# A change to a kernel

A Trainium2 kernel in raw Bass. Each change is traced through the code before it is run; then its result is given, and at the end why.

## The inputs

From the reference program:

~~~python
kernel_name = 'mk_cond_resid_d4_seqx_r4_03d825'
~~~

The reference program's inputs, by name, type and shape:

~~~text
x: float32 [64, 64, 512]
itok_B_1_198: int32 [64]
itok_B_0_7: int32 [64]
itok_B_0_6: int32 [64]
itok_B_0_3: int32 [64]
L0_cond_weights: float32 [200, 64, 64]
L1_cond_weights: float32 [8, 64, 64]
L2_cond_W: float32 [512, 512]
L2_cond_A: float32 [8, 16, 512]
L2_cond_Bm: float32 [8, 512, 16]
L2_cond_scalings: float32 [8]
L3_cond_W_base: float32 [512, 512]
L3_cond_Wt: float32 [512, 512]
L3_cond_A: float32 [4, 16, 512]
L3_cond_B_w: float32 [4, 512, 16]
L3_cond_Wp: float32 [512, 512]
L3_cond_scaling: float32 [4]
~~~

## The kernel

This version passes the check below. Parts that the changes do not touch are left out, as marked.

~~~python
from contextlib import ExitStack
import concourse.bass as bass
from concourse import mybir
F32 = mybir.dt.float32
F32R = mybir.dt.float32r
I32 = mybir.dt.int32
ALU = mybir.AluOpType
ACT = mybir.ActivationFunctionType
ET = mybir.EngineType
NP = 32
KC = 4
NX = 4
NS = 4
NTA = 4
NV = 8
NM = 4
NY = 4
NO = 3
NU = 2
QB = 4
A3T, A2T, B2T, B3T, A2N = 0, 256, 768, 1280, 1536
WA_COLS = 2048
ID, MB, AM, SC2, SC3 = 0, 128, 130, 138, 139
CC_COLS = 140
def build(nc, xT, wa, cc, w2, wbt, wt, wpt, w0t, w1, ivec, ireg, icon, out):
    vd = nc.dram_tensor("v_table", (384, 512), F32).ap()
    with ExitStack() as ctx:
        def sb(name, shape, dt=F32):
            return ctx.enter_context(nc.sbuf_tensor(name, shape, dt))
        X = sb("X", [128, NX, 2, KC, 128])
        XS = sb("XS", [128, NS, KC, 256], F32R)
        FH = sb("FH", [128, KC, 512], F32R)
        FL = sb("FL", [128, KC, 512], F32R)
        TA2 = sb("TA2", [128, 8, 8, 16], F32R)
        TA3 = sb("TA3", [128, 8, 4, 8, 16], F32R)
        TAP = sb("TAP", [128, NTA, 8, 64], F32R)
        VP = sb("VP", [128, NV, 512], F32R)
        G3S = VP[:, :, :].rearrange("p (k h) n -> p k h n", h=2)
        W0G = sb("W0G", [128, 2 * QB, 64])
        BD0 = sb("BD0", [128, 2 * QB, 128])
        BD1 = sb("BD1", [128, 2 * QB, 128])
        W1I = sb("W1I", [128, 8, 64])
        MS = sb("MS", [128, NM, 2, 128], F32R)
        YS = sb("YS", [128, NY, 2, 512], F32R)
        W2S = YS
        OUT = sb("OUT", [128, NO, 2, 512])
        WPT = OUT[:, 0:2, :, :].rearrange("p a b n -> p (a b) n")
        B2S = sb("B2S", [128, KC, 2, 128], F32R)
        CU = sb("CU", [128, NU, 256])
        DU = sb("DU", [128, NU, 256])
        UU = sb("UU", [128, NU, 128])
        US = sb("US", [128, NU, 2, 128], F32R)
        WA = sb("WA", [128, WA_COLS])
        CC = sb("CC", [128, CC_COLS])
        W2 = sb("W2", [128, KC, 512])
        G3 = sb("G3", [128, KC, 512])
        WT = sb("WT", [128, KC, 512])
        W1R = sb("W1R", [128, 8, 64])
        PT = sb("PT", [128, KC, 64])
        BASE = sb("BASE", [128, KC, 64])
        AMS = sb("AMS", [128, 8])
        BDM = sb("BDM", [128, 8, 64])
        T3 = sb("T3", [128, 2, 512])
        V2S = sb("V2S", [128, 2, 512], F32R)
        V3S = sb("V3S", [64, 2, 512], F32R)
        IV = sb("IV", [128, 64], I32)
        IC = sb("IC", [128, 2], I32)
        IX = sb("IX", [128, 64], I32)
        IR = sb("IR", [1, 192], I32)
        bank = {n: ctx.enter_context(nc.psum_tensor(n, [128, 512], F32))
                for n in ("Y0", "Y1", "Z0", "Z1", "U0", "U1", "M0", "M1")}
        PTB, BASEB, BPB = bank["U0"], bank["U0"], bank["M0"]
        V3B, V2B = bank["U1"], bank["M1"]
        A3B = [bank[n] for n in ("M0", "M1", "U1", "Z0")]
        FB = [bank[n] for n in ("Y0", "Y1", "Z0", "Z1")]
        def sem(name):
            return ctx.enter_context(nc.semaphore(name))
# ... lines 78 to 80 left out
        s_in = {n: sem(f"s_{n}") for n in ("ix", "cc", "wa", "wt", "wpt", "w1")}
# ... lines 82 to 88 left out
        def step(e, name, fn):
            steps[e].append(fn)
            place[e][name] = len(steps[e])
        def after(eng, e, *name):
            eng.wait_ge(done[e], place[e][name])
        def prod(eng, o, pairs):
            for n, (l, r) in enumerate(pairs):
                last = eng.matmul(o, l, r, start=(n == 0), stop=(n == len(pairs) - 1))
            return last
        def twice(ap, n=64):
            return ap.rearrange("p (o n) -> p o n", o=1).broadcast_to([128, 2, n])
        def wa_k(at, n, k):
            return WA[:, at + n * k:at + n * (k + 1)]
        def pe_f(k):
            def f(eng):
                after(eng, "dve", "w2l", k)
                after(eng, "pool", "g3l", k)
                for c in range(KC):
                    t = slice(128 * c, 128 * c + 128)
                    for n, (l, r) in enumerate(((0, 0), (0, 1), (1, 0))):
                        last = eng.matmul(FB[c][:, :], W2S[:, k, l, t], G3S[:, k, r, :],
                                          start=(k == 0 and n == 0), stop=(k == KC - 1 and n == 2))
                return last
            return f
        def pe_v2(eng):
# ... lines 114 to 116 left out
        def pe_pt(eng):
            eng.wait_ge(s_in["wt"], 16)
            for c in range(KC):
                last = prod(eng, PTB[:, 128 * c:128 * c + 128],
                            [(WT[:, k, 128 * c:128 * c + 128], twice(wa_k(A3T, 64, k))) for k in range(KC)])
            return last
        def pe_v3(eng):
            eng.wait_ge(s_in["wpt"], 16)
            return prod(eng, V3B[0:64, :], [(wa_k(B3T, 64, k), WPT[:, k, :]) for k in range(KC)])
        def pe_bp(eng):
            after(eng, "act", "pt")
            return prod(eng, BPB[:, 0:128], [(wa_k(B2T, 128, k), twice(PT[:, k, :])) for k in range(KC)])
# ... lines 129 to 132 left out
            return last
        def pe_a3(k):
            def f(eng):
                after(eng, "dve", "bdm")
                if k == 1:
                    after(eng, "dve", "v2l")
                if k == 2:
                    after(eng, "dve", "v3l")
                if k == 3:
                    after(eng, "dve", "fl", 2)
                return eng.matmul(A3B[k][:, :], WA[:, A2N + 128 * k:A2N + 128 * k + 128],
                                  BDM[:, :, :].rearrange("p a n -> p (a n)"), start=True, stop=True)
            return f
        def pe_m(i):
            def f(eng):
                after(eng, "pool", "bd", i // QB)
                if i < 2:
                    after(eng, "dve", "t3", i)
                else:
                    after(eng, "dve", "ml", i - 2)
                s = i % (2 * QB)
                return eng.matmul(bank[f"M{i % 2}"][:, 0:128], BD0[:, s, :], BD1[:, s, :], start=True, stop=True)
            return f
        def pe_lr1(i):
            def f(eng):
                after(eng, "dve", "xl", i)
# ... lines 159 to 169 left out
        def pe_main(i):
            def f(eng):
                after(eng, "dve", "xl", i)
                if i < 2:
                    after(eng, "dve", "fl", 3)
                else:
                    after(eng, "dve", "yl", i - 2)
                o, s = bank[f"Y{i % 2}"][:, :], i % NS
                for k in range(KC):
                    hi, lo = XS[:, s, k, 0:128], XS[:, s, k, 128:256]
                    eng.matmul(o, hi, FH[:, k, :], start=(k == 0), stop=False)
                    eng.matmul(o, hi, FL[:, k, :], start=False, stop=False)
                    last = eng.matmul(o, lo, FH[:, k, :], start=False, stop=False)
                return last
            return f
        def pe_lr2(i):
            def f(eng):
                o = bank[f"Y{i % 2}"][:, :]
                after(eng, "dve", "ul", i)
                eng.wait_ge(s_v[i % NV], 16 * (i // NV + 1))
                eng.matmul(o, US[:, i % NU, 0, :], VP[:, i % NV, :], start=False, stop=False)
                return eng.matmul(o, US[:, i % NU, 1, :], VP[:, i % NV, :], start=False, stop=True)
            return f
        def pe_left(i):
            def f(eng):
                after(eng, "dve", "yl", i)
                after(eng, "dve", "ml", i)
                if i == 0:
                    after(eng, "dve", "t3", 3)
                if i >= 2:
                    after(eng, "act", "out", i - 2)
                m, y = MS[:, i % NM, :, :], YS[:, i % NY, :, :]
                return prod(eng, bank[f"Z{i % 2}"][:, :],
                            [(m[:, 0, :], y[:, 0, :]), (m[:, 0, :], y[:, 1, :]), (m[:, 1, :], y[:, 0, :])])
            return f
        def act_copy(out_, in_, *waits):
            def f(eng):
                for w in waits:
                    w(eng)
                return eng.activation(out_, in_, ACT.Copy)
            return f
        def w_step(e, *name):
            return lambda eng: after(eng, e, *name)
        def w_sem(s, v):
            return lambda eng: eng.wait_ge(s, v)
        def act_vh(dst, src, scale, *waits):
            def f(eng):
                for w in waits:
                    w(eng)
                return eng.activation(dst, src, ACT.Copy, scale=scale)
            return f
        def act_xh(i):
            def f(eng):
                g = i // 2
                eng.wait_ge(s_x[g % NX], 16 * (g // NX + 1))
                if i >= NS:
                    after(eng, "pe", "main", i - NS)
                    after(eng, "pe", "lr1", i - NS)
                return eng.activation(XS[:, i % NS, :, 0:128], X[:, g % NX, i % 2, :, :], ACT.Copy)
            return f
        def act_cu(i):
            def f(eng):
                after(eng, "pe", "lr1", i)
                if i >= NU:
                    after(eng, "dve", "du", i - NU)
                u = bank[f"U{i % 2}"]
                eng.activation(CU[0:64, i % NU, :], u[64:128, 0:256], ACT.Copy)
                return eng.activation(CU[64:128, i % NU, :], u[0:64, 0:256], ACT.Copy)
            return f
        def act_uh(i):
            def f(eng):
                after(eng, "dve", "uu", i)
                if i >= NU:
                    after(eng, "pe", "lr2", i - NU)
                for b in range(2):
                    c = slice(64 * b, 64 * b + 64)
                    last = eng.activation(US[:, i % NU, 0, c], UU[:, i % NU, c], ACT.Copy,
                                          scale=CC[:, MB + b:MB + b + 1])
                return last
            return f
        def act_mh(i):
            def f(eng):
                after(eng, "pe", "m", i)
                if i >= NM:
                    after(eng, "pe", "left", i - NM)
                return eng.activation(MS[:, i % NM, 0, :], bank[f"M{i % 2}"][:, 0:128], ACT.Copy)
            return f
        def act_yh(i):
            def f(eng):
                after(eng, "pe", "lr2", i)
                if i >= NY:
                    after(eng, "pe", "left", i - NY)
                return eng.activation(YS[:, i % NY, 0, :], bank[f"Y{i % 2}"][:, :], ACT.Copy)
            return f
        def act_out(i):
            def f(eng):
                g = i // 2
                after(eng, "pe", "left", i)
                if g >= NO:
                    eng.wait_ge(s_o[g % NO], 16 * (g // NO))
                return eng.activation(OUT[:, g % NO, i % 2, :], bank[f"Z{i % 2}"][:, :], ACT.Copy)
            return f
        def f32(ap):
            return ap.bitcast(F32)
        def minus(dst, src, high, *waits):
            def f(eng):
                for w in waits:
                    w(eng)
                return eng.tensor_tensor(dst, src, f32(high), ALU.subtract)
            return f
        def plus_identity(t, s, k):
            def f(eng):
                eng.wait_ge(s_in["cc"], 16)
                eng.wait_ge(s, 16)
                d = t[:, k, 128 * k:128 * k + 128]
                return eng.tensor_tensor(d, d, CC[:, ID:ID + 128], ALU.add)
            return f
        def dve_idx(eng):
            eng.wait_ge(s_in["ix"], 48)
            eng.tensor_scalar(IX[:, 0:32], IV[:, 0:32], 64.0, None, ALU.mult)
            return eng.tensor_scalar(IX[:, 32:64], IV[:, 32:64], 16.0, None, ALU.mult)
        def dve_idx2(eng):
            after(eng, "dve", "idx")
            for j in range(2):
                t = IX[:, 32 * j:32 * j + 32]
                last = eng.tensor_tensor(t, t, IC[:, j:j + 1].broadcast_to([128, 32]), ALU.add)
            return last
        def dve_w1(eng):
            eng.wait_ge(s_in["w1"], 32)
            eng.wait_ge(s_in["cc"], 16)
            for h in range(2):
                p = slice(64 * h, 64 * h + 64)
# ... lines 302 to 305 left out
        def dve_ams(eng):
            eng.wait_ge(s_in["cc"], 16)
            return eng.tensor_scalar(AMS[:, :], CC[:, AM:AM + 8], CC[:, SC2:SC2 + 1], None, ALU.mult)
        def dve_bdm(eng):
            after(eng, "pe", "bp")
            after(eng, "dve", "ams")
            return eng.tensor_tensor(BDM[:, :, :],
                                     BPB[:, 0:64].rearrange("p (o n) -> p o n", o=1).broadcast_to([128, 8, 64]),
                                     AMS[:, :].rearrange("p (a o) -> p a o", o=1).broadcast_to([128, 8, 64]),
                                     ALU.mult)
        def ta3(k, h):
            return TA3[:, :, :, 2 * k + h, :].rearrange("p a e r -> p (a e) r")
        def dve_t3(k):
            def f(eng):
                after(eng, "pe", "a3", k)
                after(eng, "act", "base")
                if k >= 2:
                    after(eng, "dve", "a3l", k - 2)
                    after(eng, "act", "a3h", k - 2)
                return eng.tensor_tensor(T3[:, k % 2, :].rearrange("p (a n) -> p a n", a=8),
                                         A3B[k][:, :].rearrange("p (a n) -> p a n", a=8),
                                         BASE[:, k:k + 1, :].broadcast_to([128, 8, 64]), ALU.add)
            return f
        def dve_vl(dst, src, scale, high, *waits):
            def f(eng):
                for w in waits:
                    w(eng)
                return eng.scalar_tensor_tensor(out=dst, in0=src, scalar=scale, in1=f32(high),
                                                op0=ALU.mult, op1=ALU.subtract)
            return f
        def dve_xl(i):
            def f(eng):
                after(eng, "act", "xh", i)
                return eng.tensor_tensor(XS[:, i % NS, :, 128:256], X[:, (i // 2) % NX, i % 2, :, :],
                                         f32(XS[:, i % NS, :, 0:128]), ALU.subtract)
            return f
        def dve_tap(i, sel):
            def f(eng):
                if i >= NTA:
# ... lines 345 to 357 left out
            return f
        def dve_du(i):
            def f(eng):
                after(eng, "act", "cu", i)
                if i >= NU:
                    after(eng, "dve", "uu", i - NU)
                return eng.tensor_tensor(DU[:, i % NU, :], bank[f"U{i % 2}"][:, 0:256], CU[:, i % NU, :], ALU.add)
            return f
        def dve_uu(i):
            def f(eng):
                after(eng, "dve", "du", i)
                if i >= NU:
                    after(eng, "act", "uh", i - NU)
                    after(eng, "dve", "ul", i - NU)
                d = DU[:, i % NU, :]
                return eng.tensor_tensor(UU[:, i % NU, :], d[:, 0:128], d[:, 128:256], ALU.add)
            return f
        def dve_ul(i):
            def f(eng):
                after(eng, "act", "uh", i)
                for b in range(2):
                    c = slice(64 * b, 64 * b + 64)
                    last = eng.scalar_tensor_tensor(out=US[:, i % NU, 1, c], in0=UU[:, i % NU, c],
                                                    scalar=CC[:, MB + b:MB + b + 1],
                                                    in1=f32(US[:, i % NU, 0, c]), op0=ALU.mult, op1=ALU.subtract)
                return last
            return f
        def dve_ml(i):
            return minus(MS[:, i % NM, 1, :], bank[f"M{i % 2}"][:, 0:128], MS[:, i % NM, 0, :],
                         w_step("act", "mh", i))
        def dve_yl(i):
            return minus(YS[:, i % NY, 1, :], bank[f"Y{i % 2}"][:, :], YS[:, i % NY, 0, :],
                         w_step("act", "yh", i))
        def pool_zero(eng):
            eng.memset(BD0[:, :, :], 0.0)
            return eng.memset(BD1[:, :, :], 0.0)
        def pool_g3l(k):
            return minus(G3S[:, k, 1, :], G3[:, k, :], G3S[:, k, 0, :], w_step("act", "g3h", k))
        def pool_w0(q, least=0, most=QB):
            def f(eng):
                if q == 0:
                    after(eng, "dve", "idx2")
                if q >= 2:
                    after(eng, "pool", "bd", q - 2)
                for j in range(least, most):
                    i = QB * q + j
                    eng.indirect_dma_start(out=W0G[:, i % (2 * QB), :], out_offset=None, in_=w0t,
                                           in_offset=bass.IndirectOffsetOnAxis(ap=IX[:, i:i + 1], axis=0)
                                           ).then_inc(s_g[q % 2], 16)
            return f
        def pool_v(i):
            def f(eng):
                after(eng, "pool", "bd", i // QB)
                if i == 0:
                    eng.wait_ge(s_vt, 64)
                if i >= NV:
                    after(eng, "pe", "lr2", i - NV)
                eng.indirect_dma_start(out=f32(VP[:, i % NV, :]), out_offset=None, in_=vd,
                                       in_offset=bass.IndirectOffsetOnAxis(ap=IX[:, 32 + i:33 + i], axis=0)
                                       ).then_inc(s_v[i % NV], 16)
            return f
        def pool_bd(q, sel):
            def f(eng):
                if q == 0:
                    after(eng, "pool", "g3l", KC - 1)
                    after(eng, "dve", "w1i")
                    eng.wait_ge(s_in["cc"], 16)
                if q >= 2:
                    after(eng, "pe", "m", QB * (q - 1) - 1)
# ... lines 427 to 442 left out
                return last
            return f
        for k in range(KC):
            step("pe", ("f", k), pe_f(k))
        step("pe", ("v2",), pe_v2)
        step("pe", ("pt",), pe_pt)
        step("pe", ("v3",), pe_v3)
        step("pe", ("bp",), pe_bp)
        step("pe", ("base",), pe_base)
        for k in range(KC):
            step("pe", ("a3", k), pe_a3(k))
        for i in range(2):
            step("pe", ("m", i), pe_m(i))
        step("pe", ("main", 0), pe_main(0))
        step("pe", ("lr1", 0), pe_lr1(0))
        step("pe", ("lr1", 1), pe_lr1(1))
        step("pe", ("main", 1), pe_main(1))
        step("pe", ("lr2", 0), pe_lr2(0))
        for i in range(1, NP):
            if i + 1 < NP:
                step("pe", ("lr1", i + 1), pe_lr1(i + 1))
                step("pe", ("m", i + 1), pe_m(i + 1))
            if i > 1:
                step("pe", ("main", i), pe_main(i))
            step("pe", ("lr2", i), pe_lr2(i))
            step("pe", ("left", i - 1), pe_left(i - 1))
        step("pe", ("left", NP - 1), pe_left(NP - 1))
        sc2, sc3 = CC[:, SC2:SC2 + 1], CC[0:64, SC3:SC3 + 1]
        a2v = WA[:, A2T:A2T + 512].rearrange("p (k a r) -> p k a r", k=KC, a=8)
        def act_a2h(eng):
            eng.wait_ge(s_in["wa"], 16)
            for k in range(KC):
                last = eng.activation(TA2[:, :, 2 * k, :], a2v[:, k, :, :], ACT.Copy)
            return last
        def dve_a2l(eng):
            after(eng, "act", "a2h")
            for k in range(KC):
                last = eng.tensor_tensor(TA2[:, :, 2 * k + 1, :], a2v[:, k, :, :], f32(TA2[:, :, 2 * k, :]),
                                         ALU.subtract)
            return last
        b2v = WA[:, B2T:B2T + 512].rearrange("p (k n) -> p k n", k=KC)
        for k in range(KC):
            step("act", ("w2h", k), act_copy(W2S[:, k, 0, :], W2[:, k, :], w_step("dve", "g2", k)))
            step("act", ("g3h", k), act_copy(G3S[:, k, 0, :], G3[:, k, :], w_step("dve", "g3", k)))
        step("act", ("b2h",), act_copy(B2S[:, :, 0, :], b2v, w_sem(s_in["wa"], 16)))
        step("act", ("a2h",), act_a2h)
        step("act", ("xh", 0), act_xh(0))
        for c in range(KC):
            step("act", ("fh", c), act_copy(FH[:, c, :], FB[c][:, :], w_step("pe", "f", KC - 1)))
        step("act", ("v2h",), act_vh(V2S[:, 0, :], V2B[:, :], sc2, w_step("pe", "v2"), w_sem(s_in["cc"], 16)))
        step("act", ("xh", 1), act_xh(1))
        step("act", ("pt",), act_copy(PT[:, :, :], PTB[:, :].rearrange("p (k n) -> p k n", k=KC)[:, :, 0:64],
                                      w_step("pe", "pt")))
        step("act", ("v3h",), act_vh(V3S[:, 0, :], V3B[0:64, :], sc3, w_step("pe", "v3")))
        step("act", ("xh", 2), act_xh(2))
        step("act", ("base",), act_copy(BASE[:, :, :], BASEB[:, :].rearrange("p (k n) -> p k n", k=KC)[:, :, 0:64],
                                        w_step("pe", "base")))
        for k in range(KC):
            step("act", ("a3h", k), act_copy(ta3(k, 0), T3[:, k % 2, :].rearrange("p (c r) -> p c r", r=16),
                                             w_step("dve", "t3", k)))
        for i in range(2):
            step("act", ("mh", i), act_mh(i))
        step("act", ("xh", 3), act_xh(3))
        for i in range(2):
            step("act", ("cu", i), act_cu(i))
        for i in range(2):
            step("act", ("uh", i), act_uh(i))
        for i in range(1, NP + 2):
            if i + 1 < NP:
                step("act", ("cu", i + 1), act_cu(i + 1))
            if 1 <= i <= NP:
                step("act", ("yh", i - 1), act_yh(i - 1))
            if i + 1 < NP:
                step("act", ("uh", i + 1), act_uh(i + 1))
                step("act", ("mh", i + 1), act_mh(i + 1))
            if i >= 2:
                step("act", ("out", i - 2), act_out(i - 2))
            if i + 3 < NP:
                step("act", ("xh", i + 3), act_xh(i + 3))
        for k in range(KC):
            step("dve", ("g2", k), plus_identity(W2, s_w2[k], k))
            step("dve", ("g3", k), plus_identity(G3, s_wbt[k], k))
            if k == 0:
                step("dve", ("idx",), dve_idx)
                step("dve", ("idx2",), dve_idx2)
            step("dve", ("w2l", k), minus(W2S[:, k, 1, :], W2[:, k, :], W2S[:, k, 0, :], w_step("act", "w2h", k)))
        step("dve", ("b2l",), minus(B2S[:, :, 1, :], b2v, B2S[:, :, 0, :], w_step("act", "b2h")))
        step("dve", ("ams",), dve_ams)
        step("dve", ("w1i",), dve_w1)
        step("dve", ("xl", 0), dve_xl(0))
        for c in range(KC):
            step("dve", ("fl", c), minus(FL[:, c, :], FB[c][:, :], FH[:, c, :], w_step("act", "fh", c)))
        step("dve", ("v2l",), dve_vl(V2S[:, 1, :], V2B[:, :], sc2, V2S[:, 0, :], w_step("act", "v2h")))
        step("dve", ("xl", 1), dve_xl(1))
        step("dve", ("a2l",), dve_a2l)
        step("dve", ("v3l",), dve_vl(V3S[:, 1, :], V3B[0:64, :], sc3, V3S[:, 0, :], w_step("act", "v3h")))
        step("dve", ("bdm",), dve_bdm)
        step("dve", ("xl", 2), dve_xl(2))
        step("dve", ("t3", 0), dve_t3(0))
        step("dve", ("t3", 1), dve_t3(1))
# ... lines 543 to 547 left out
        selp, seld = {}, {}
# ... lines 549 to 552 left out
        def load_ae(g):
            def f(eng):
                a = loads(ET.DVE, 64 + 16 * g, 16, 7)
                e = loads(ET.DVE, 128 + 16 * g, 16, 3)
                for b in range(16):
                    seld[16 * g + b] = (a[b], e[b])
            return f
        pre = {("dve", ("ams",)): load_ae(0)}
        for i in range(2):
            step("dve", ("tap", i), dve_tap(i, seld))
        for i in range(2):
            step("dve", ("ml", i), dve_ml(i))
        for i in range(2):
            step("dve", ("du", i), dve_du(i))
            step("dve", ("uu", i), dve_uu(i))
        step("dve", ("tap", 2), dve_tap(2, seld))
        for i in range(2):
            step("dve", ("ul", i), dve_ul(i))
        step("dve", ("xl", 3), dve_xl(3))
        for i in range(1, NP + 1):
            if i + 1 < NP:
                step("dve", ("du", i + 1), dve_du(i + 1))
                step("dve", ("uu", i + 1), dve_uu(i + 1))
            if 1 <= i <= NP:
                step("dve", ("yl", i - 1), dve_yl(i - 1))
            if i + 1 < NP:
                step("dve", ("ul", i + 1), dve_ul(i + 1))
                step("dve", ("ml", i + 1), dve_ml(i + 1))
            if i + 2 < NP:
                if (i + 2) % 8 == 0:
                    pre[("dve", ("tap", i + 2))] = load_ae((i + 2) // 8)
                step("dve", ("tap", i + 2), dve_tap(i + 2, seld))
            if i + 3 < NP:
                step("dve", ("xl", i + 3), dve_xl(i + 3))
        def load_w1(g):
            def f(eng):
                for b, v in enumerate(loads(ET.Pool, 32 * g, 32, 7)):
                    selp[32 * g + b] = v
            return f
        pool = [(("zero",), pool_zero), (("g3l", 0), pool_g3l(0)), (None, pool_w0(0, 0, 1)),
                (("g3l", 1), pool_g3l(1)), (None, pool_w0(0, 1, 2)), (("g3l", 2), pool_g3l(2)),
                (None, pool_w0(0, 2, 3)), (("g3l", 3), pool_g3l(3)), (None, pool_w0(0, 3, 4)),
                (None, pool_w0(1)), (("bd", 0), pool_bd(0, selp))]
        NQ = NP // QB
# ... lines 597 to 616 left out
        def _(eng):
            for k in range(KC):
                eng.dma_start(W2[:, k, :], w2[:, k, :]).then_inc(s_w2[k], 16)
                eng.dma_start(G3[:, k, :], wbt[:, k, :]).then_inc(s_wbt[k], 16)
                if k == 0:
                    eng.dma_start(CC[:, :], cc).then_inc(s_in["cc"], 16)
                    eng.dma_start(IV[:, :], ivec).then_inc(s_in["ix"], 16)
                    eng.dma_start(IC[:, :], icon).then_inc(s_in["ix"], 16)
                    eng.dma_start(IR[:, :], ireg).then_inc(s_in["ix"], 16)
            eng.dma_start(WA[:, :], wa).then_inc(s_in["wa"], 16)
            for h in range(2):
                eng.dma_start(W1R[64 * h:64 * h + 64, :, :], w1).then_inc(s_in["w1"], 16)
            eng.dma_start(WT[:, :, :], wt).then_inc(s_in["wt"], 16)
            def load_x(g):
                if g >= NX:
                    after(eng, "dve", "xl", 2 * (g - NX) + 1)
                eng.dma_start(X[:, g % NX, :, :, :], xT[g]).then_inc(s_x[g % NX], 16)
            def store(g):
                after(eng, "act", "out", 2 * g + 1)
                eng.dma_start(out[256 * g:256 * g + 256, :].rearrange("(j p) n -> p j n", p=128),
                              OUT[:, g % NO, :, :]).then_inc(s_o[g % NO], 16)
            load_x(0)
            eng.dma_start(WPT[:, :, :], wpt).then_inc(s_in["wpt"], 16)
            load_x(1)
            after(eng, "dve", "v2l")
# ... lines 642 to 644 left out
            for h in range(2):
                eng.dma_start(vd[192 * h + 128:192 * h + 192, :], f32(V3S[:, h, :])).then_inc(s_vt, 16)
            for g in range(2, NX):
                load_x(g)
# ... lines 649 to 652 left out
            for s in range(NO):
                eng.wait_ge(s_o[s], 16 * len(range(s, NP // 2, NO)))
        @block.tensor
        def _(eng):
            run("pe", eng)
        @block.scalar
        def _(eng):
            run("act", eng)
        @block.vector
        def _(eng):
            run("dve", eng)
        @block.gpsimd
        def _(eng):
            for name, fn in pool:
                if name is not None and name[0] == "bd" and name[1] % 4 == 0:
                    eng.wait_ge(s_in["ix"], 48)
                    load_w1(name[1] // 4)(eng)
                last = fn(eng)
                if name is not None:
                    last.then_inc(done["pool"], 1)
def kernel(x, itok_B_1_198, itok_B_0_7, itok_B_0_6, itok_B_0_3, L0_cond_weights, L1_cond_weights,
           L2_cond_W, L2_cond_A, L2_cond_Bm, L2_cond_scalings, L3_cond_W_base, L3_cond_Wt, L3_cond_A,
# ... lines 675 to 681 left out
    def chunks(m):
        n = m.shape[1]
        return m.reshape(4, 128, n).transpose(1, 0, 2).reshape(128, 4 * n)
    a2, b2, a3, b3 = f(L2_cond_A), f(L2_cond_Bm), f(L3_cond_A), f(L3_cond_B_w)
    wa = np.concatenate([
        chunks(a3.transpose(2, 0, 1).reshape(512, 64)),
        chunks(a2.transpose(2, 0, 1).reshape(512, 128)),
        chunks(b2.transpose(1, 0, 2).reshape(512, 128)),
        chunks(b3.transpose(1, 0, 2).reshape(512, 64)),
        a2.reshape(128, 512)], axis=1)
# ... lines 692 to 695 left out
    sc3 = np.concatenate([np.repeat(f(L3_cond_scaling), 16)] * 2)[:, None]
    cc = np.concatenate([np.eye(128, dtype=np.float32), masks.astype(np.float32), am.astype(np.float32),
                         sc2, sc3], axis=1)
    xT = x.reshape(4096, 512).T.reshape(4, 128, 16, 2, 128).transpose(2, 1, 3, 0, 4)
    layer = (p // 16) % 2
    ivec = np.concatenate([
        np.repeat(i0.reshape(32, 2).T, 64, axis=0),
        np.stack([np.repeat(np.stack([ia.reshape(32, 2).T, ie.reshape(32, 2).T], axis=1), 16, axis=1)] * 2)
        .reshape(128, 32)], axis=1)
    icon = np.stack([p % 64, (p // 64) * 192 + layer * 128 + p % 16], axis=1).astype(np.int32)
    ireg = np.concatenate([i1, ia, ie])[None, :]
    arrays = {
        "xT": xT, "wa": wa, "cc": cc,
        "w2": chunks(f(L2_cond_W)), "wbt": chunks(f(L3_cond_W_base).T),
        "wt": chunks(f(L3_cond_Wt)), "wpt": chunks(f(L3_cond_Wp).T),
        "w0t": f(L0_cond_weights).transpose(0, 2, 1).reshape(12800, 64),
        "w1": f(L1_cond_weights).transpose(1, 0, 2),
        "ivec": ivec, "ireg": ireg, "icon": icon,
    }
    arrays = {n: np.ascontiguousarray(a) for n, a in arrays.items()}
    nc = bacc.Bacc("TRN2", target_bir_lowering=False, num_devices=1)
    ap = {n: nc.dram_tensor(n, a.shape, mybir.dt.from_np(a.dtype), kind="ExternalInput").ap()
          for n, a in arrays.items()}
    out = nc.dram_tensor("out", (64, 64, 512), F32, kind="ExternalOutput").ap()
# ... lines 720 to 725 left out
~~~

## The check

Each version is built for the chip and then run in the instruction-level simulator with its race detector on. The run must end, and the outputs must be finite and agree with the reference within bounds. A version can fail by a data race, a semaphore race, a deadlock, NaN or inf, wrong values, a read of memory that it has not written, or a refusal by the build. The simulator fills memory that was never written with NaN and refuses most reads of bytes that still belong to an earlier tile. The race detector takes semaphore waits and drains, with what follows from them, as order. Queue order serves between TensorE's matmuls and transposes, except in the row-tile case below; on another engine it does not order a compute instruction's write after an earlier compute instruction's read, whatever the distance. It also counts as data races, when nothing orders them, two engines on one PSUM bank and 32-partition quadrant, reads included; two matmuls from different row tiles of one tiling mode into one bank and quadrant; and two Pool instructions in which different Q7 cores both read or both write the same 16 partitions, the cores being counted from each operand's start partition. A wait on an engine's compute instruction covers its earlier compute instructions. Most reads of SBUF or PSUM bytes last written under another tensor's name are refused, padding included.

## Change 1, to the kernel above

~~~diff
--- before.py
+++ after.py
@@ -22,7 +22,7 @@
 WA_COLS = 2048
 ID, MB, AM, SC2, SC3 = 0, 128, 130, 138, 139
 CC_COLS = 140
-def build(nc, xT, wa, cc, w2, wbt, wt, wpt, w0t, w1, ivec, ireg, icon, out):
+def build(nc, xT, wa, cc, w2, wbt, wt, wpt, w0t, w1, ivec, ireg, out):
     vd = nc.dram_tensor("v_table", (384, 512), F32).ap()
     with ExitStack() as ctx:
         def sb(name, shape, dt=F32):
@@ -59,19 +59,22 @@
         PT = sb("PT", [128, KC, 64])
         BASE = sb("BASE", [128, KC, 64])
         AMS = sb("AMS", [128, 8])
-        BDM = sb("BDM", [128, 8, 64])
+        BDM = W1R[:, :, :].rearrange("p a n -> p (a n)")
+        BDS = sb("BDS", [128, 2, 512], F32R)
+        A2S = sb("A2S", [128, 2, 512], F32R)
+        B3S = sb("B3S", [128, KC, 2, 64], F32R)
+        WPS = YS
         T3 = sb("T3", [128, 2, 512])
         V2S = sb("V2S", [128, 2, 512], F32R)
         V3S = sb("V3S", [64, 2, 512], F32R)
-        IV = sb("IV", [128, 64], I32)
-        IC = sb("IC", [128, 2], I32)
+        IV = sb("IV", [128, 66], I32)
         IX = sb("IX", [128, 64], I32)
         IR = sb("IR", [1, 192], I32)
         bank = {n: ctx.enter_context(nc.psum_tensor(n, [128, 512], F32))
-                for n in ("Y0", "Y1", "Z0", "Z1", "U0", "U1", "M0", "M1")}
-        PTB, BASEB, BPB = bank["U0"], bank["U0"], bank["M0"]
-        V3B, V2B = bank["U1"], bank["M1"]
-        A3B = [bank[n] for n in ("M0", "M1", "U1", "Z0")]
+                for n in ("Y0", "Y1", "Y2", "Z0", "Z1", "U0", "U1", "M")}
+        PTB, BASEB, BPB = bank["U0"], bank["U0"], bank["M"]
+        V3B, V2B = bank["U1"], bank["Y2"]
+        A3B = [bank[n] for n in ("M", "Z1", "U1", "Z0")]
         FB = [bank[n] for n in ("Y0", "Y1", "Z0", "Z1")]
         def sem(name):
             return ctx.enter_context(nc.semaphore(name))
@@ -99,15 +102,19 @@
             return ap.rearrange("p (o n) -> p o n", o=1).broadcast_to([128, 2, n])
         def wa_k(at, n, k):
             return WA[:, at + n * k:at + n * (k + 1)]
-        def pe_f(k):
-            def f(eng):
-                after(eng, "dve", "w2l", k)
-                after(eng, "pool", "g3l", k)
+        def pe_f(k, l, r):
+            def f(eng):
+                if (l, r) == (0, 0):
+                    after(eng, "act", "w2h", k)
+                    after(eng, "dve" if k == 0 else "act", "g3h", k)
+                elif r:
+                    after(eng, "dve" if k == 0 else "pool", "g3l", k)
+                else:
+                    after(eng, "pool" if k == 0 else "dve", "w2l", k)
                 for c in range(KC):
                     t = slice(128 * c, 128 * c + 128)
-                    for n, (l, r) in enumerate(((0, 0), (0, 1), (1, 0))):
-                        last = eng.matmul(FB[c][:, :], W2S[:, k, l, t], G3S[:, k, r, :],
-                                          start=(k == 0 and n == 0), stop=(k == KC - 1 and n == 2))
+                    last = eng.matmul(FB[c][:, :], W2S[:, k, l, t], G3S[:, k, r, :],
+                                      start=(k == 0 and l + r == 0), stop=(k == KC - 1 and r == 1))
                 return last
             return f
         def pe_v2(eng):
@@ -121,8 +128,10 @@
                             [(WT[:, k, 128 * c:128 * c + 128], twice(wa_k(A3T, 64, k))) for k in range(KC)])
             return last
         def pe_v3(eng):
-            eng.wait_ge(s_in["wpt"], 16)
-            return prod(eng, V3B[0:64, :], [(wa_k(B3T, 64, k), WPT[:, k, :]) for k in range(KC)])
+            after(eng, "dve", "b3l")
+            after(eng, "dve", "wpl")
+            return prod(eng, V3B[:, :], [(B3S[:, k, :, :].rearrange("p h n -> p (h n)"), WPS[:, k, r, :])
+                                         for k in range(KC) for r in range(2)])
         def pe_bp(eng):
             after(eng, "act", "pt")
             return prod(eng, BPB[:, 0:128], [(wa_k(B2T, 128, k), twice(PT[:, k, :])) for k in range(KC)])
@@ -133,25 +142,26 @@
             return last
         def pe_a3(k):
             def f(eng):
-                after(eng, "dve", "bdm")
+                after(eng, "dve", "a2nl")
+                after(eng, "dve", "bdl")
                 if k == 1:
-                    after(eng, "dve", "v2l")
+                    after(eng, "dve", "fl", 3)
                 if k == 2:
-                    after(eng, "dve", "v3l")
+                    after(eng, "dve", "v3d")
                 if k == 3:
                     after(eng, "dve", "fl", 2)
-                return eng.matmul(A3B[k][:, :], WA[:, A2N + 128 * k:A2N + 128 * k + 128],
-                                  BDM[:, :, :].rearrange("p a n -> p (a n)"), start=True, stop=True)
+                t = slice(128 * k, 128 * k + 128)
+                return prod(eng, A3B[k][:, :], [(A2S[:, l, t], BDS[:, r, :]) for l, r in ((0, 0), (0, 1), (1, 0))])
             return f
         def pe_m(i):
             def f(eng):
                 after(eng, "pool", "bd", i // QB)
-                if i < 2:
-                    after(eng, "dve", "t3", i)
+                if i == 0:
+                    after(eng, "dve", "t3", 0)
                 else:
-                    after(eng, "dve", "ml", i - 2)
+                    after(eng, "dve", "ml", i - 1)
                 s = i % (2 * QB)
-                return eng.matmul(bank[f"M{i % 2}"][:, 0:128], BD0[:, s, :], BD1[:, s, :], start=True, stop=True)
+                return eng.matmul(bank["M"][:, 0:128], BD0[:, s, :], BD1[:, s, :], start=True, stop=True)
             return f
         def pe_lr1(i):
             def f(eng):
@@ -170,11 +180,12 @@
         def pe_main(i):
             def f(eng):
                 after(eng, "dve", "xl", i)
-                if i < 2:
+                if i < 3:
                     after(eng, "dve", "fl", 3)
+                    after(eng, "dve", "v2l")
                 else:
-                    after(eng, "dve", "yl", i - 2)
-                o, s = bank[f"Y{i % 2}"][:, :], i % NS
+                    after(eng, "dve", "yl", i - 3)
+                o, s = bank[f"Y{i % 3}"][:, :], i % NS
                 for k in range(KC):
                     hi, lo = XS[:, s, k, 0:128], XS[:, s, k, 128:256]
                     eng.matmul(o, hi, FH[:, k, :], start=(k == 0), stop=False)
@@ -184,7 +195,7 @@
             return f
         def pe_lr2(i):
             def f(eng):
-                o = bank[f"Y{i % 2}"][:, :]
+                o = bank[f"Y{i % 3}"][:, :]
                 after(eng, "dve", "ul", i)
                 eng.wait_ge(s_v[i % NV], 16 * (i // NV + 1))
                 eng.matmul(o, US[:, i % NU, 0, :], VP[:, i % NV, :], start=False, stop=False)
@@ -194,7 +205,7 @@
             def f(eng):
                 after(eng, "dve", "yl", i)
                 after(eng, "dve", "ml", i)
-                if i == 0:
+                if i < 2:
                     after(eng, "dve", "t3", 3)
                 if i >= 2:
                     after(eng, "act", "out", i - 2)
@@ -252,14 +263,14 @@
                 after(eng, "pe", "m", i)
                 if i >= NM:
                     after(eng, "pe", "left", i - NM)
-                return eng.activation(MS[:, i % NM, 0, :], bank[f"M{i % 2}"][:, 0:128], ACT.Copy)
+                return eng.activation(MS[:, i % NM, 0, :], bank["M"][:, 0:128], ACT.Copy)
             return f
         def act_yh(i):
             def f(eng):
                 after(eng, "pe", "lr2", i)
                 if i >= NY:
                     after(eng, "pe", "left", i - NY)
-                return eng.activation(YS[:, i % NY, 0, :], bank[f"Y{i % 2}"][:, :], ACT.Copy)
+                return eng.activation(YS[:, i % NY, 0, :], bank[f"Y{i % 3}"][:, :], ACT.Copy)
             return f
         def act_out(i):
             def f(eng):
@@ -285,14 +296,14 @@
                 return eng.tensor_tensor(d, d, CC[:, ID:ID + 128], ALU.add)
             return f
         def dve_idx(eng):
-            eng.wait_ge(s_in["ix"], 48)
+            eng.wait_ge(s_in["ix"], 32)
             eng.tensor_scalar(IX[:, 0:32], IV[:, 0:32], 64.0, None, ALU.mult)
             return eng.tensor_scalar(IX[:, 32:64], IV[:, 32:64], 16.0, None, ALU.mult)
         def dve_idx2(eng):
             after(eng, "dve", "idx")
             for j in range(2):
                 t = IX[:, 32 * j:32 * j + 32]
-                last = eng.tensor_tensor(t, t, IC[:, j:j + 1].broadcast_to([128, 32]), ALU.add)
+                last = eng.tensor_tensor(t, t, IV[:, 64 + j:65 + j].broadcast_to([128, 32]), ALU.add)
             return last
         def dve_w1(eng):
             eng.wait_ge(s_in["w1"], 32)
@@ -309,7 +320,7 @@
         def dve_bdm(eng):
             after(eng, "pe", "bp")
             after(eng, "dve", "ams")
-            return eng.tensor_tensor(BDM[:, :, :],
+            return eng.tensor_tensor(BDM[:, :].rearrange("p (a n) -> p a n", a=8),
                                      BPB[:, 0:64].rearrange("p (o n) -> p o n", o=1).broadcast_to([128, 8, 64]),
                                      AMS[:, :].rearrange("p (a o) -> p a o", o=1).broadcast_to([128, 8, 64]),
                                      ALU.mult)
@@ -383,15 +394,17 @@
                 return last
             return f
         def dve_ml(i):
-            return minus(MS[:, i % NM, 1, :], bank[f"M{i % 2}"][:, 0:128], MS[:, i % NM, 0, :],
+            return minus(MS[:, i % NM, 1, :], bank["M"][:, 0:128], MS[:, i % NM, 0, :],
                          w_step("act", "mh", i))
         def dve_yl(i):
-            return minus(YS[:, i % NY, 1, :], bank[f"Y{i % 2}"][:, :], YS[:, i % NY, 0, :],
+            return minus(YS[:, i % NY, 1, :], bank[f"Y{i % 3}"][:, :], YS[:, i % NY, 0, :],
                          w_step("act", "yh", i))
         def pool_zero(eng):
             eng.memset(BD0[:, :, :], 0.0)
             return eng.memset(BD1[:, :, :], 0.0)
         def pool_g3l(k):
+            if k == 0:
+                return minus(W2S[:, 0, 1, :], W2[:, 0, :], W2S[:, 0, 0, :], w_step("act", "w2h", 0))
             return minus(G3S[:, k, 1, :], G3[:, k, :], G3S[:, k, 0, :], w_step("act", "g3h", k))
         def pool_w0(q, least=0, most=QB):
             def f(eng):
@@ -443,7 +456,8 @@
                 return last
             return f
         for k in range(KC):
-            step("pe", ("f", k), pe_f(k))
+            for l, r in ((0, 0), (0, 1), (1, 0)) if k == 0 else ((0, 0), (1, 0), (0, 1)):
+                step("pe", ("f", k, l, r), pe_f(k, l, r))
         step("pe", ("v2",), pe_v2)
         step("pe", ("pt",), pe_pt)
         step("pe", ("v3",), pe_v3)
@@ -451,21 +465,29 @@
         step("pe", ("base",), pe_base)
         for k in range(KC):
             step("pe", ("a3", k), pe_a3(k))
-        for i in range(2):
-            step("pe", ("m", i), pe_m(i))
         step("pe", ("main", 0), pe_main(0))
+        step("pe", ("m", 0), pe_m(0))
+        step("pe", ("main", 1), pe_main(1))
         step("pe", ("lr1", 0), pe_lr1(0))
         step("pe", ("lr1", 1), pe_lr1(1))
-        step("pe", ("main", 1), pe_main(1))
+        step("pe", ("m", 1), pe_m(1))
+        step("pe", ("main", 2), pe_main(2))
         step("pe", ("lr2", 0), pe_lr2(0))
-        for i in range(1, NP):
+        step("pe", ("lr1", 2), pe_lr1(2))
+        step("pe", ("m", 2), pe_m(2))
+        step("pe", ("lr2", 1), pe_lr2(1))
+        step("pe", ("lr1", 3), pe_lr1(3))
+        step("pe", ("m", 3), pe_m(3))
+        step("pe", ("left", 0), pe_left(0))
+        for i in range(3, NP):
+            step("pe", ("main", i), pe_main(i))
+            step("pe", ("lr2", i - 1), pe_lr2(i - 1))
             if i + 1 < NP:
                 step("pe", ("lr1", i + 1), pe_lr1(i + 1))
                 step("pe", ("m", i + 1), pe_m(i + 1))
-            if i > 1:
-                step("pe", ("main", i), pe_main(i))
-            step("pe", ("lr2", i), pe_lr2(i))
-            step("pe", ("left", i - 1), pe_left(i - 1))
+            step("pe", ("left", i - 2), pe_left(i - 2))
+        step("pe", ("lr2", NP - 1), pe_lr2(NP - 1))
+        step("pe", ("left", NP - 2), pe_left(NP - 2))
         step("pe", ("left", NP - 1), pe_left(NP - 1))
         sc2, sc3 = CC[:, SC2:SC2 + 1], CC[0:64, SC3:SC3 + 1]
         a2v = WA[:, A2T:A2T + 512].rearrange("p (k a r) -> p k a r", k=KC, a=8)
@@ -481,62 +503,79 @@
                                          ALU.subtract)
             return last
         b2v = WA[:, B2T:B2T + 512].rearrange("p (k n) -> p k n", k=KC)
-        for k in range(KC):
+        b3v = WA[:, B3T:B3T + 256].rearrange("p (k n) -> p k n", k=KC)
+        a2n = WA[:, A2N:A2N + 512]
+        last_f = ("pe", "f", KC - 1, 0, 1)
+        step("act", ("w2h", 0), act_copy(W2S[:, 0, 0, :], W2[:, 0, :], w_step("dve", "g2", 0)))
+        for k in range(1, KC):
             step("act", ("w2h", k), act_copy(W2S[:, k, 0, :], W2[:, k, :], w_step("dve", "g2", k)))
             step("act", ("g3h", k), act_copy(G3S[:, k, 0, :], G3[:, k, :], w_step("dve", "g3", k)))
         step("act", ("b2h",), act_copy(B2S[:, :, 0, :], b2v, w_sem(s_in["wa"], 16)))
+        step("act", ("b3h",), act_copy(B3S[:, :, 0, :], b3v, w_sem(s_in["wa"], 16)))
         step("act", ("a2h",), act_a2h)
+        step("act", ("a2nh",), act_copy(A2S[:, 0, :], a2n))
         step("act", ("xh", 0), act_xh(0))
         for c in range(KC):
-            step("act", ("fh", c), act_copy(FH[:, c, :], FB[c][:, :], w_step("pe", "f", KC - 1)))
+            step("act", ("fh", c), act_copy(FH[:, c, :], FB[c][:, :], w_step(*last_f)))
         step("act", ("v2h",), act_vh(V2S[:, 0, :], V2B[:, :], sc2, w_step("pe", "v2"), w_sem(s_in["cc"], 16)))
-        step("act", ("xh", 1), act_xh(1))
+        step("act", ("wph",), act_copy(WPS[:, :, 0, :], WPT[:, :, :], w_sem(s_in["wpt"], 16)))
         step("act", ("pt",), act_copy(PT[:, :, :], PTB[:, :].rearrange("p (k n) -> p k n", k=KC)[:, :, 0:64],
                                       w_step("pe", "pt")))
-        step("act", ("v3h",), act_vh(V3S[:, 0, :], V3B[0:64, :], sc3, w_step("pe", "v3")))
+        step("act", ("xh", 1), act_xh(1))
+        step("act", ("v3c",), act_copy(T3[0:64, 0, :], V3B[64:128, :], w_step("pe", "v3")))
+        step("act", ("v3h",), act_vh(V3S[:, 0, :], T3[0:64, 1, :], sc3, w_step("dve", "v3d")))
+        step("act", ("bdh",), act_copy(BDS[:, 0, :], BDM[:, :], w_step("dve", "bdm")))
         step("act", ("xh", 2), act_xh(2))
         step("act", ("base",), act_copy(BASE[:, :, :], BASEB[:, :].rearrange("p (k n) -> p k n", k=KC)[:, :, 0:64],
                                         w_step("pe", "base")))
         for k in range(KC):
             step("act", ("a3h", k), act_copy(ta3(k, 0), T3[:, k % 2, :].rearrange("p (c r) -> p c r", r=16),
                                              w_step("dve", "t3", k)))
-        for i in range(2):
-            step("act", ("mh", i), act_mh(i))
-        step("act", ("xh", 3), act_xh(3))
-        for i in range(2):
-            step("act", ("cu", i), act_cu(i))
-        for i in range(2):
-            step("act", ("uh", i), act_uh(i))
-        for i in range(1, NP + 2):
-            if i + 1 < NP:
-                step("act", ("cu", i + 1), act_cu(i + 1))
+        for i in range(NP + 3):
+            if i < NP:
+                step("act", ("cu", i), act_cu(i))
+            if i >= 3:
+                step("act", ("out", i - 3), act_out(i - 3))
+            if i < NP:
+                step("act", ("uh", i), act_uh(i))
+                step("act", ("mh", i), act_mh(i))
+            if i + 3 < NP:
+                step("act", ("xh", i + 3), act_xh(i + 3))
             if 1 <= i <= NP:
                 step("act", ("yh", i - 1), act_yh(i - 1))
-            if i + 1 < NP:
-                step("act", ("uh", i + 1), act_uh(i + 1))
-                step("act", ("mh", i + 1), act_mh(i + 1))
-            if i >= 2:
-                step("act", ("out", i - 2), act_out(i - 2))
-            if i + 3 < NP:
-                step("act", ("xh", i + 3), act_xh(i + 3))
+        def g3h0(eng):
+            after(eng, "dve", "g3", 0)
+            return eng.tensor_copy(G3S[:, 0, 0, :], G3[:, 0, :])
+        def v3d(eng):
+            after(eng, "act", "v3c")
+            return eng.tensor_tensor(T3[0:64, 1, :], V3B[0:64, :], T3[0:64, 0, :], ALU.add)
         for k in range(KC):
             step("dve", ("g2", k), plus_identity(W2, s_w2[k], k))
             step("dve", ("g3", k), plus_identity(G3, s_wbt[k], k))
             if k == 0:
+                step("dve", ("g3h", 0), g3h0)
+                step("dve", ("g3l", 0), minus(G3S[:, 0, 1, :], G3[:, 0, :], G3S[:, 0, 0, :], w_step("dve", "g3h", 0)))
+            else:
+                step("dve", ("w2l", k), minus(W2S[:, k, 1, :], W2[:, k, :], W2S[:, k, 0, :], w_step("act", "w2h", k)))
+            if k == 1:
                 step("dve", ("idx",), dve_idx)
                 step("dve", ("idx2",), dve_idx2)
-            step("dve", ("w2l", k), minus(W2S[:, k, 1, :], W2[:, k, :], W2S[:, k, 0, :], w_step("act", "w2h", k)))
         step("dve", ("b2l",), minus(B2S[:, :, 1, :], b2v, B2S[:, :, 0, :], w_step("act", "b2h")))
+        step("dve", ("b3l",), minus(B3S[:, :, 1, :], b3v, B3S[:, :, 0, :], w_step("act", "b3h")))
         step("dve", ("ams",), dve_ams)
         step("dve", ("w1i",), dve_w1)
         step("dve", ("xl", 0), dve_xl(0))
         for c in range(KC):
             step("dve", ("fl", c), minus(FL[:, c, :], FB[c][:, :], FH[:, c, :], w_step("act", "fh", c)))
         step("dve", ("v2l",), dve_vl(V2S[:, 1, :], V2B[:, :], sc2, V2S[:, 0, :], w_step("act", "v2h")))
+        step("dve", ("wpl",), minus(WPS[:, :, 1, :], WPT[:, :, :], WPS[:, :, 0, :], w_step("act", "wph")))
+        step("dve", ("a2nl",), minus(A2S[:, 1, :], a2n, A2S[:, 0, :], w_step("act", "a2nh")))
         step("dve", ("xl", 1), dve_xl(1))
+        step("dve", ("v3d",), v3d)
+        step("dve", ("v3l",), dve_vl(V3S[:, 1, :], T3[0:64, 1, :], sc3, V3S[:, 0, :], w_step("act", "v3h")))
+        step("dve", ("bdm",), dve_bdm)
+        step("dve", ("bdl",), minus(BDS[:, 1, :], BDM[:, :], BDS[:, 0, :], w_step("act", "bdh")))
         step("dve", ("a2l",), dve_a2l)
-        step("dve", ("v3l",), dve_vl(V3S[:, 1, :], V3B[0:64, :], sc3, V3S[:, 0, :], w_step("act", "v3h")))
-        step("dve", ("bdm",), dve_bdm)
         step("dve", ("xl", 2), dve_xl(2))
         step("dve", ("t3", 0), dve_t3(0))
         step("dve", ("t3", 1), dve_t3(1))
@@ -560,36 +599,27 @@
         pre = {("dve", ("ams",)): load_ae(0)}
         for i in range(2):
             step("dve", ("tap", i), dve_tap(i, seld))
-        for i in range(2):
-            step("dve", ("ml", i), dve_ml(i))
-        for i in range(2):
-            step("dve", ("du", i), dve_du(i))
-            step("dve", ("uu", i), dve_uu(i))
-        step("dve", ("tap", 2), dve_tap(2, seld))
-        for i in range(2):
-            step("dve", ("ul", i), dve_ul(i))
-        step("dve", ("xl", 3), dve_xl(3))
-        for i in range(1, NP + 1):
-            if i + 1 < NP:
-                step("dve", ("du", i + 1), dve_du(i + 1))
-                step("dve", ("uu", i + 1), dve_uu(i + 1))
-            if 1 <= i <= NP:
-                step("dve", ("yl", i - 1), dve_yl(i - 1))
-            if i + 1 < NP:
-                step("dve", ("ul", i + 1), dve_ul(i + 1))
-                step("dve", ("ml", i + 1), dve_ml(i + 1))
+        for i in range(NP + 1):
+            if i < NP:
+                step("dve", ("du", i), dve_du(i))
+                step("dve", ("uu", i), dve_uu(i))
+                step("dve", ("ul", i), dve_ul(i))
             if i + 2 < NP:
                 if (i + 2) % 8 == 0:
                     pre[("dve", ("tap", i + 2))] = load_ae((i + 2) // 8)
                 step("dve", ("tap", i + 2), dve_tap(i + 2, seld))
+            if i < NP:
+                step("dve", ("ml", i), dve_ml(i))
             if i + 3 < NP:
                 step("dve", ("xl", i + 3), dve_xl(i + 3))
+            if i >= 1:
+                step("dve", ("yl", i - 1), dve_yl(i - 1))
         def load_w1(g):
             def f(eng):
                 for b, v in enumerate(loads(ET.Pool, 32 * g, 32, 7)):
                     selp[32 * g + b] = v
             return f
-        pool = [(("zero",), pool_zero), (("g3l", 0), pool_g3l(0)), (None, pool_w0(0, 0, 1)),
+        pool = [(("zero",), pool_zero), (("w2l", 0), pool_g3l(0)), (None, pool_w0(0, 0, 1)),
                 (("g3l", 1), pool_g3l(1)), (None, pool_w0(0, 1, 2)), (("g3l", 2), pool_g3l(2)),
                 (None, pool_w0(0, 2, 3)), (("g3l", 3), pool_g3l(3)), (None, pool_w0(0, 3, 4)),
                 (None, pool_w0(1)), (("bd", 0), pool_bd(0, selp))]
@@ -620,8 +650,8 @@
                 eng.dma_start(G3[:, k, :], wbt[:, k, :]).then_inc(s_wbt[k], 16)
                 if k == 0:
                     eng.dma_start(CC[:, :], cc).then_inc(s_in["cc"], 16)
+                if k == 1:
                     eng.dma_start(IV[:, :], ivec).then_inc(s_in["ix"], 16)
-                    eng.dma_start(IC[:, :], icon).then_inc(s_in["ix"], 16)
                     eng.dma_start(IR[:, :], ireg).then_inc(s_in["ix"], 16)
             eng.dma_start(WA[:, :], wa).then_inc(s_in["wa"], 16)
             for h in range(2):
@@ -665,7 +695,7 @@
         def _(eng):
             for name, fn in pool:
                 if name is not None and name[0] == "bd" and name[1] % 4 == 0:
-                    eng.wait_ge(s_in["ix"], 48)
+                    eng.wait_ge(s_in["ix"], 32)
                     load_w1(name[1] // 4)(eng)
                 last = fn(eng)
                 if name is not None:
@@ -698,11 +728,12 @@
                          sc2, sc3], axis=1)
     xT = x.reshape(4096, 512).T.reshape(4, 128, 16, 2, 128).transpose(2, 1, 3, 0, 4)
     layer = (p // 16) % 2
+    icon = np.stack([p % 64, (p // 64) * 192 + layer * 128 + p % 16], axis=1).astype(np.int32)
     ivec = np.concatenate([
         np.repeat(i0.reshape(32, 2).T, 64, axis=0),
         np.stack([np.repeat(np.stack([ia.reshape(32, 2).T, ie.reshape(32, 2).T], axis=1), 16, axis=1)] * 2)
-        .reshape(128, 32)], axis=1)
-    icon = np.stack([p % 64, (p // 64) * 192 + layer * 128 + p % 16], axis=1).astype(np.int32)
+        .reshape(128, 32),
+        icon], axis=1)
     ireg = np.concatenate([i1, ia, ie])[None, :]
     arrays = {
         "xT": xT, "wa": wa, "cc": cc,
@@ -710,7 +741,7 @@
         "wt": chunks(f(L3_cond_Wt)), "wpt": chunks(f(L3_cond_Wp).T),
         "w0t": f(L0_cond_weights).transpose(0, 2, 1).reshape(12800, 64),
         "w1": f(L1_cond_weights).transpose(1, 0, 2),
-        "ivec": ivec, "ireg": ireg, "icon": icon,
+        "ivec": ivec, "ireg": ireg,
     }
     arrays = {n: np.ascontiguousarray(a) for n, a in arrays.items()}
     nc = bacc.Bacc("TRN2", target_bir_lowering=False, num_devices=1)
~~~

### Trace

1. The hunks in order.
   - `build` and the host code drop `icon`; its two columns join `ivec`, and `IV` becomes [128, 66].
   - `BDM` becomes a flat view of `W1R`. `BDS`, `A2S` and `B3S` are new. `WPS = YS`.
   - Banks become Y0, Y1, Y2, Z0, Z1, U0, U1, M. V2B is Y2, BPB is M, and A3B is M, Z1, U1, Z0.
   - `pe_f` is split into three steps per k. `pe_v3` and `pe_a3` use split operands.
   - `pe_m`, `pe_main`, `pe_lr2`, `pe_left`, mh, yh, ml and yl follow the new banks.
   - The ix waits fall from 48 to 32.
   - `w2l 0` moves to Pool; `g3h 0` and `g3l 0` move to DVE.
   - PE, ACT and DVE step lists are reordered, with new steps b3h, a2nh, wph, v3c, bdh, b3l, wpl, a2nl, v3d and bdl.
   - The IV and IR loads move to k == 1.

2. Host and index data. `icon` is now computed after `layer`, then joined: 32 + 32 + 2 = 66 columns. `dve_idx2` reads `IV[:, 64 + j:65 + j]`, the old `IC` column. Two DMAs raise `s_in["ix"]`, so 2 × 16 = 32 meets both printed waits. The call of `build` is left out and cannot be checked.

3. Space per partition, in bytes. X and XS 32768; FH and FL 16384; TA2 4096; TA3 16384; TAP 8192; VP 16384; W0G 2048; BD0 and BD1 8192; W1I 2048; MS 4096; YS 16384; OUT 12288; B2S 4096. That is 143360. CU, DU, UU and US add 7168; WA 8192; CC 560; W2, G3 and WT 24576; W1R 2048; PT and BASE 2048; AMS 32; giving 187984. T3, V2S and V3S add 12288; BDS, A2S and B3S 10240; IV, IX and IR 264 + 256 + 768. The total is 211800. The Trainium skill's SBUF page gives about 208 KiB usable on trn2, or 212992, so about 1.1 KiB stays free, more than small rounding needs. PSUM holds eight banks of 2 KiB: exactly full.

4. `pe_f`. Does each operand have a waited writer? For k = 0, (0,0) waits act w2h 0 and dve g3h 0; (0,1) waits dve g3l 0; (1,0) waits pool w2l 0. For k ≥ 1, act w2h and g3h, then dve w2l, then pool g3l. `start` holds only at k = 0, (0,0), once per bank, and the last step is ("f", 3, 0, 1), which is `last_f`. On DVE, g3h0 waits g3 0 and g3l 0 waits g3h 0. Pool's second entry, now `w2l 0`, waits only act w2h 0. `idx2`, after DVE's w2l 1, needs nothing from Pool, so Pool's first gather cannot be in a cycle. The place table for Pool is in left-out lines.

5. `WPS` over `W2S`. Can wph overwrite W2S during a read? ACT reaches wph after `fh`, which waited `last_f`; that PE step followed waits on all w2l steps. v2h, also earlier on ACT, waited pe v2, so even an unseen W2S read there is finished. wpl waits wph. PE v3 waits wpl and b3l, then reads. yh 0 waits pe lr2 0, later on the same PE queue than v3. The name is YS throughout. `WPT` lies in OUT: out 0 waits left 0, which waits yl 0, which covers wpl and through it wph. These overlays are ordered.

6. `BDM` over `W1R`. dve_w1 reads W1R and bdm writes it, both on DVE, where queue order does not order a write after a read. bdm waits `ams`, which precedes `w1i`, so that wait alone is insufficient. The other wait is pe bp: PE passed v3 before it, and v3 waited dve wpl, which is after w1i on DVE. Hence w1i completes before bdm starts. The unseen body of pool_bd could read W1R, but its printed wait on w1i points at W1I; nothing printed shows a Pool read of W1R.

7. V3. The lhsT `B3S[:, k, :, :]` has 128 columns, high then low; the output has 128 partitions. Eight matmuls accumulate each part of B3 against both parts of Wp. v3c copies partitions 64–127 to `T3[0:64, 0, :]`, and v3d adds partitions 0–63 into `T3[0:64, 1, :]`: one PSUM and one SBUF input, which the skill's PSUM page allows for VectorE. The sum is B3·Wp. v3h waits v3d and v3l waits v3h.
   Can t3 0 or t3 1 overwrite T3 early? They wait a3, which waits bdl; bdl is later than v3d and v3l, and it waited bdh, later than v3h on ACT. U1 is reused by a3 2 after v3d, itself after v3c. Ordered on every side.

8. a3 and the banks. a2nh has no wait of its own, but b2h earlier on ACT waited `wa`; a2nl waits a2nh. The pairs (0,0), (0,1), (1,0) give the split product. a3 0 in M follows bdl, hence bdm's read of BPB. a3 1 in Z1 waits fl 3 (FB[3] is Z1); a3 3 in Z0 waits fl 2. m 0 waits t3 0. left 0 and left 1 wait t3 3, covering Z0 and Z1. main 0 to 2 wait fl 3 and v2l, covering Y0, Y1 and the V2B reads in Y2.

9. Prologue deadlock test. ACT runs v2h, wph, pt, xh1, v3c, v3h, bdh, xh2, base. DVE runs v2l, wpl, a2nl, xl1, v3d, v3l, bdm, bdl, a2l, xl2, t3. PE runs v2, pt, v3, bp, base, a3. wpl needs wph; v3 needs wpl; bp needs act pt, which needs pe pt, before v3; v3c needs v3; bdm needs bp; bdh needs bdm; a3 needs bdl. Each edge points to something already reachable. WPT is loaded before the sync queue's v2l wait.

10. Loop, first trips. PE: main0, m0, main1, lr1 0, lr1 1, m1 (ml 0), main2, lr2 0, lr1 2, m2 (ml 1), lr2 1, lr1 3, m3 (ml 2), left 0. DVE trip 0: du0, uu0, ul0, tap2, ml0, xl3; trip 1: du1, uu1, ul1, tap3, ml1, xl4, yl0. ACT trip 0: cu0, uh0, mh0, xh3; trip 1: cu1, uh1, mh1, xh4, yh0.
    ml0 needs mh0, from m0 before lr1 0. lr2 0 needs ul0. m2 needs ml1, from mh1 and m1. lr1 3 needs xl3 and presumably tap 3, both issued before anything that depends on it. At ACT trip 3, out 0 needs left 0, after m3, which needs only ml2 from trip 2. No wait goes backwards.

11. Middle and end. At trip 10, cu10 needs lr1 10, in PE trip 9 after main 9 (yl 6) and lr2 8 (ul 8). out 7 needs left 7, behind m10 (ml 9). xh13 needs main 9 and lr1 9. yh9 needs lr2 9, behind main 10 (yl 7), and left 5. All come from earlier trips. ACT runs to i = 34, giving out 31; DVE to i = 32, giving yl 31; PE ends with lr2 31, left 30, left 31. Every index appears once. The waits inside pe_lr1 and dve_tap are left out; U banks keep their former users there.

12. Loop reuse. M: m i waits ml i−1, which waits mh i−1, so neither reader overlaps the write. Y(i%3): main i waits yl i−3, after yh i−3. US: uh i waits lr2 i−2, and ul i follows uh i. YS: yh i waits left i−4. XS: xh i waits main and lr1 i−4. Pool's gather into VP waits s_vt; the V stores follow v2l, behind all G3S reads. Ordered with one bank fewer for M.

13. Weighing. No fault follows from the printed lines. The riskiest new access is bdm's write into W1R, closed by `after(eng, "pe", "bp")` through PE's earlier wait on dve wpl. What remains is the tight but fitting SBUF total and the unseen lr1, tap, run and build-call lines. The forecast is a pass.

Verdict before the run: it passes the check (chance of passing: 84 in 100).

### Result

The version passed the check.

## Why change 1 passed

A near version was refused by the build:

~~~text
AssertionError: ran out of SBUF while allocating tensor IV (dt.int32[128, 66]); need 264B, have 256B (base=229088, top=229344)
  line 753, in kernel: build(nc, **ap, out=out.rearrange("b c t -> (b c) t"))
  line 70, in build: IV = sb("IV", [128, 66], I32)
  line 29, in sb: return ctx.enter_context(nc.sbuf_tensor(name, shape, dt))
~~~

From that version to this one:

~~~diff
--- before.py
+++ after.py
@@ -60,5 +60,5 @@
         BASE = sb("BASE", [128, KC, 64])
         AMS = sb("AMS", [128, 8])
-        BDM = sb("BDM", [128, 512])
+        BDM = W1R[:, :, :].rearrange("p a n -> p (a n)")
         BDS = sb("BDS", [128, 2, 512], F32R)
         A2S = sb("A2S", [128, 2, 512], F32R)
~~~

The easiest break was space. The near version gave `BDM` its own `sb("BDM", [128, 512])`, 512 × 4 = 2048 bytes per partition. Its message names `IV`: base 229088, top 229344, so 256 bytes left and 264 needed. `IX` (256) and `IR` (768) would still have followed. The rule, that allocations must fit below that top, comes from the message.

The passing line is `BDM = W1R[:, :, :].rearrange("p a n -> p (a n)")`. Without the 2048 bytes, `IV` would start at 227040; adding 264 + 256 + 768 reaches 228328, which leaves 1016 if no padding is added (computed, not run).

Sharing the bytes raises an order question: `bdm` overwrites what `w1i` likely reads (only the first lines of `dve_w1` are printed, and the read is not among them). Queue order on the vector engine does not order a write after a read. `dve_bdm` has `after(eng, "pe", "bp")`. Before `bp`, the tensor queue ran `pe_v3`, which has `after(eng, "dve", "wpl")`, and `wpl` comes after `w1i` in the vector list. A wait on a step covers the earlier ones, so the read is finished. The bytes stay under the name `W1R`, so no read crosses tensor names.

On a chip. No chip run of this version is shown, and a pass in the simulator leaves that open.

The trace in hindsight. The forecast was right. Step 6 decided it, with step 3 for space. Step 3's 211800 recounts correctly, and the message confirms that the margin was tight: with 2048 bytes more, the build fails at `IV`. Its "about 1.1 KiB stays free" is a little high: by the message's base and top, at most 1016 bytes stay free.

Step 10: "which needs only ml2" is false; `pe_m(3)` also waits on pool `bd` 0, already met by `m` 0. Step 11: "All come from earlier trips" is false for `lr2` 9, which the tensor loop issues at i = 10; its own wait on `ul` 9, and the wait on `yl` 7 in `main` 10 before it, are on steps of earlier trips.

Step 10's "presumably tap 3" is a guess about left-out `pe_lr1`; steps 2, 4, 6 and 11 also touched left-out lines. The pass settles for the simulator the doubts over `W1R`, the Pool place table, the `build` call and the U banks.

To carry over. When a change in a nearly full SBUF makes a new buffer a view of an old one, add up the bytes with and without the view, then trace a wait that puts the old buffer's last read before the new write, since vector queue order is not enough for the check.
